# Layer-norm statistics taken tile by tile as rows are finished, in the output, cross and feed-forward phases, with the first group's cross-phase norm moved into the tile loop and a shorter look-ahead in the last down projection

A Trainium2 kernel in raw Bass, reviewed for correctness before it was run.

## The reference

~~~python
import numpy as np
import jax
import jax.numpy as jnp
def _softmax(x, axis=-1):
    return jax.nn.softmax(x, axis=axis)
def _gelu(x):
    return jax.nn.gelu(x, approximate=True)
def _silu(x):
    return jax.nn.silu(x)
def _sigmoid(x):
    return jax.nn.sigmoid(x)
def _layernorm(x, axis=-1, eps=1e-05):
    m = jnp.mean(x, axis=axis, keepdims=True)
    v = jnp.var(x, axis=axis, keepdims=True)
    return (x - m) / jnp.sqrt(v + eps)
def _scatter_add(tgt, idx, src, axis=0):
    return tgt.at[idx].add(src)
def _segment_sum(src, seg, n):
    return jax.ops.segment_sum(src, seg, n)
kernel_name = 'mk_decoder_postln_d1_seqx_r4_c392f3'
def setup_inputs(seed: int=0):
    np.random.seed(seed)
    _w = jnp.asarray
    def _rec_inputs():
        import jax
        import jax.numpy as jnp
        _rk = jax.random.key(seed)
        x = -0.000125 + 0.9999 * jax.random.normal(jax.random.fold_in(_rk, 1), (2, 512, 1024), jnp.float32)
        _lenS = 512 - jax.random.randint(jax.random.fold_in(_rk, 7), (2,), 0, max(1, 512 // 4) + 1, jnp.int32)
        _lenS2 = 1024 - jax.random.randint(jax.random.fold_in(_rk, 8), (2,), 0, max(1, 1024 // 4) + 1, jnp.int32)
        _ctx_4096P = jax.random.normal(jax.random.fold_in(_rk, 11), (2, 16, 1024), jnp.float32)
        _ctx_4096c = jax.random.dirichlet(jax.random.fold_in(_rk, 511), 0.3 * jnp.ones((16,), jnp.float32), (2, 1024))
        _ctx_4096t = jnp.einsum('bsk,bkd->bsd', _ctx_4096c, _ctx_4096P)
        _ctx_4096t = _ctx_4096t * jax.lax.rsqrt(jnp.mean(jnp.square(_ctx_4096t)) + 1e-12) * 0.953939
        ctx_4096 = -5.72187e-05 + 0.999849 * (_ctx_4096t + 0.3 * jax.random.normal(jax.random.fold_in(_rk, 611), (2, 1024, 1024), jnp.float32))
        return (x, ctx_4096)
    x, ctx_4096 = _rec_inputs()
    def _L0_attn_setup():
        import jax, jax.numpy as jnp
        import numpy as np
        EMBED = 1024
        HEADS = 16
        HEAD_DIM = EMBED // HEADS
        ROT = 64
        B, S = (1, 512)
        MASK_VAL = -1000000000.0
        def _rotate_every_two(x):
            r = jnp.stack((x[..., 1::2], x[..., ::2]), axis=-1)
            return r.reshape(x.shape)
        def _fixed_pos_embedding(seq_len, rot_dim):
            inv_freq = 1.0 / 10000.0 ** (jnp.arange(0, rot_dim, 2, dtype=jnp.float32) / rot_dim)
            t = jnp.arange(seq_len, dtype=jnp.float32)
            sinusoid = jnp.einsum('i,j->ij', t, inv_freq)
            return (jnp.sin(sinusoid), jnp.cos(sinusoid))
        def _apply_rotary(x, sin, cos):
            sin = jnp.repeat(sin[None, :, None, :], 2, axis=3)
            cos = jnp.repeat(cos[None, :, None, :], 2, axis=3)
            return x * cos + _rotate_every_two(x) * sin
        key = jax.random.key(seed)
        ks = jax.random.split(key, 5)
        sc = 0.02
        return {'hidden_states': jax.random.normal(ks[0], (B, S, EMBED), jnp.float32), 'Wq': jax.random.normal(ks[1], (EMBED, EMBED), jnp.float32) * sc, 'Wk': jax.random.normal(ks[2], (EMBED, EMBED), jnp.float32) * sc, 'Wv': jax.random.normal(ks[3], (EMBED, EMBED), jnp.float32) * sc, 'Wo': jax.random.normal(ks[4], (EMBED, EMBED), jnp.float32) * sc}
    _L0_attn_all = _L0_attn_setup()
    _L0_attn_in = {k: v for k, v in _L0_attn_all.items() if k in ('Wq', 'Wk', 'Wv', 'Wo')}
    del _L0_attn_all
    def _L0_xattn_setup():
        import jax, jax.numpy as jnp
        import numpy as np
        QMIN = 0.0
        QMAX = 255.0
        def fake_quant(x, scale, zp):
            s = scale.reshape(())
            z = zp.reshape(())
            q = jnp.clip(jnp.round(x / s + z), QMIN, QMAX)
            return (q - z) * s
        key = jax.random.key(seed)
        k1, k2 = jax.random.split(key)
        B, M, K, N = (4, 512, 1024, 1024)
        x1 = jax.random.normal(k1, (B, M, K), dtype=jnp.float32)
        x2 = jax.random.normal(k2, (B, K, N), dtype=jnp.float32)
        x1_scale = jnp.full((1,), 8.0 / 255.0, dtype=jnp.float32)
        x1_zp = jnp.full((1,), 128.0, dtype=jnp.float32)
        x2_scale = jnp.full((1,), 8.0 / 255.0, dtype=jnp.float32)
        x2_zp = jnp.full((1,), 128.0, dtype=jnp.float32)
        return {'x1': x1, 'x2': x2, 'x1_scale': x1_scale, 'x1_zp': x1_zp, 'x2_scale': x2_scale, 'x2_zp': x2_zp}
    _L0_xattn_all = _L0_xattn_setup()
    _L0_xattn_in = {k: v for k, v in _L0_xattn_all.items() if k in ('x1_scale', 'x1_zp', 'x2_scale', 'x2_zp')}
    del _L0_xattn_all
    def _L0_ffn_setup():
        import jax, jax.numpy as jnp
        import numpy as np
        B, S, DM, DFF, R = (4, 256, 1024, 2752, 16)
        BLOCK = 64
        NF4 = jnp.array([-1.0, -0.6961928009986877, -0.5250730514526367, -0.39491748809814453, -0.28444138169288635, -0.18477343022823334, -0.09105003625154495, 0.0, 0.07958029955625534, 0.16093020141124725, 0.2461123019456863, 0.33791524171829224, 0.44070982933044434, 0.5626170039176941, 0.7229568362236023, 1.0], dtype=jnp.float32)
        def dequant4(codes, absmax):
            o, i = codes.shape
            w = NF4[codes].reshape(o, i // BLOCK, BLOCK) * absmax[:, :, None]
            return w.reshape(o, i)
        key = jax.random.key(seed)
        ks = jax.random.split(key, 16)
        x1 = jax.random.normal(ks[0], (B, S, DM), jnp.float32)
        def qw(k1, k2, o, i):
            codes = jax.random.randint(k1, (o, i), 0, 16, dtype=jnp.int32)
            absmax = jax.random.uniform(k2, (o, i // BLOCK), jnp.float32) * 0.02
            return (codes, absmax)
        g_codes, g_absmax = qw(ks[1], ks[2], DFF, DM)
        u_codes, u_absmax = qw(ks[3], ks[4], DFF, DM)
        d_codes, d_absmax = qw(ks[5], ks[6], DM, DFF)
        sc = 0.02
        g_lora_a = jax.random.normal(ks[7], (DM, R), jnp.float32) * sc
        g_lora_b = jax.random.normal(ks[8], (R, DFF), jnp.float32) * sc
        u_lora_a = jax.random.normal(ks[9], (DM, R), jnp.float32) * sc
        u_lora_b = jax.random.normal(ks[10], (R, DFF), jnp.float32) * sc
        d_lora_a = jax.random.normal(ks[11], (DFF, R), jnp.float32) * sc
        d_lora_b = jax.random.normal(ks[12], (R, DM), jnp.float32) * sc
        return dict(x1=x1, g_codes=g_codes, g_absmax=g_absmax, g_lora_a=g_lora_a, g_lora_b=g_lora_b, u_codes=u_codes, u_absmax=u_absmax, u_lora_a=u_lora_a, u_lora_b=u_lora_b, d_codes=d_codes, d_absmax=d_absmax, d_lora_a=d_lora_a, d_lora_b=d_lora_b)
    _L0_ffn_all = _L0_ffn_setup()
    _L0_ffn_in = {k: v for k, v in _L0_ffn_all.items() if k in ('g_codes', 'g_absmax', 'g_lora_a', 'g_lora_b', 'u_codes', 'u_absmax', 'u_lora_a', 'u_lora_b', 'd_codes', 'd_absmax', 'd_lora_a', 'd_lora_b')}
    del _L0_ffn_all
    return {'x': x, 'ctx_4096': ctx_4096, 'L0_attn_Wq': _L0_attn_in['Wq'], 'L0_attn_Wk': _L0_attn_in['Wk'], 'L0_attn_Wv': _L0_attn_in['Wv'], 'L0_attn_Wo': _L0_attn_in['Wo'], 'L0_xattn_x1_scale': _L0_xattn_in['x1_scale'], 'L0_xattn_x1_zp': _L0_xattn_in['x1_zp'], 'L0_xattn_x2_scale': _L0_xattn_in['x2_scale'], 'L0_xattn_x2_zp': _L0_xattn_in['x2_zp'], 'L0_ffn_g_codes': _L0_ffn_in['g_codes'], 'L0_ffn_g_absmax': _L0_ffn_in['g_absmax'], 'L0_ffn_g_lora_a': _L0_ffn_in['g_lora_a'], 'L0_ffn_g_lora_b': _L0_ffn_in['g_lora_b'], 'L0_ffn_u_codes': _L0_ffn_in['u_codes'], 'L0_ffn_u_absmax': _L0_ffn_in['u_absmax'], 'L0_ffn_u_lora_a': _L0_ffn_in['u_lora_a'], 'L0_ffn_u_lora_b': _L0_ffn_in['u_lora_b'], 'L0_ffn_d_codes': _L0_ffn_in['d_codes'], 'L0_ffn_d_absmax': _L0_ffn_in['d_absmax'], 'L0_ffn_d_lora_a': _L0_ffn_in['d_lora_a'], 'L0_ffn_d_lora_b': _L0_ffn_in['d_lora_b']}
def reference(x, ctx_4096, L0_attn_Wq, L0_attn_Wk, L0_attn_Wv, L0_attn_Wo, L0_xattn_x1_scale, L0_xattn_x1_zp, L0_xattn_x2_scale, L0_xattn_x2_zp, L0_ffn_g_codes, L0_ffn_g_absmax, L0_ffn_g_lora_a, L0_ffn_g_lora_b, L0_ffn_u_codes, L0_ffn_u_absmax, L0_ffn_u_lora_a, L0_ffn_u_lora_b, L0_ffn_d_codes, L0_ffn_d_absmax, L0_ffn_d_lora_a, L0_ffn_d_lora_b):
    import jax
    import jax.numpy as jnp
    def _L0_attn_ref(hidden_states, Wq, Wk, Wv, Wo):
        import jax, jax.numpy as jnp
        import numpy as np
        EMBED = 1024
        HEADS = 16
        HEAD_DIM = EMBED // HEADS
        ROT = 64
        B, S = (1, 512)
        MASK_VAL = -1000000000.0
        def _rotate_every_two(x):
            r = jnp.stack((x[..., 1::2], x[..., ::2]), axis=-1)
            return r.reshape(x.shape)
        def _fixed_pos_embedding(seq_len, rot_dim):
            inv_freq = 1.0 / 10000.0 ** (jnp.arange(0, rot_dim, 2, dtype=jnp.float32) / rot_dim)
            t = jnp.arange(seq_len, dtype=jnp.float32)
            sinusoid = jnp.einsum('i,j->ij', t, inv_freq)
            return (jnp.sin(sinusoid), jnp.cos(sinusoid))
        def _apply_rotary(x, sin, cos):
            sin = jnp.repeat(sin[None, :, None, :], 2, axis=3)
            cos = jnp.repeat(cos[None, :, None, :], 2, axis=3)
            return x * cos + _rotate_every_two(x) * sin
        b, s, e = hidden_states.shape
        q = (hidden_states @ Wq).reshape(b, s, HEADS, HEAD_DIM)
        k = (hidden_states @ Wk).reshape(b, s, HEADS, HEAD_DIM)
        v = (hidden_states @ Wv).reshape(b, s, HEADS, HEAD_DIM)
        sin, cos = _fixed_pos_embedding(s, ROT)
        q = jnp.concatenate([_apply_rotary(q[..., :ROT], sin, cos), q[..., ROT:]], axis=-1)
        k = jnp.concatenate([_apply_rotary(k[..., :ROT], sin, cos), k[..., ROT:]], axis=-1)
        q = q.transpose(0, 2, 1, 3)
        k = k.transpose(0, 2, 1, 3)
        v = v.transpose(0, 2, 1, 3)
        logits = jnp.einsum('bhqd,bhkd->bhqk', q, k)
        causal = jnp.tril(jnp.ones((s, s), dtype=bool))[None, None]
        logits = jnp.where(causal, logits, MASK_VAL)
        logits = logits / jnp.sqrt(jnp.float32(HEAD_DIM))
        attn = jax.nn.softmax(logits, axis=-1)
        out = jnp.einsum('bhqk,bhkd->bhqd', attn, v)
        out = out.transpose(0, 2, 1, 3).reshape(b, s, e)
        return out @ Wo
    def _L0_xattn_ref(x1, x2, x1_scale, x1_zp, x2_scale, x2_zp):
        import jax, jax.numpy as jnp
        import numpy as np
        QMIN = 0.0
        QMAX = 255.0
        def fake_quant(x, scale, zp):
            s = scale.reshape(())
            z = zp.reshape(())
            q = jnp.clip(jnp.round(x / s + z), QMIN, QMAX)
            return (q - z) * s
        q1 = fake_quant(x1, x1_scale, x1_zp)
        q2 = fake_quant(x2, x2_scale, x2_zp)
        return jnp.matmul(q1, q2)
    def _L0_ffn_ref(x1, g_codes, g_absmax, g_lora_a, g_lora_b, u_codes, u_absmax, u_lora_a, u_lora_b, d_codes, d_absmax, d_lora_a, d_lora_b):
        import jax, jax.numpy as jnp
        import numpy as np
        B, S, DM, DFF, R = (4, 256, 1024, 2752, 16)
        BLOCK = 64
        NF4 = jnp.array([-1.0, -0.6961928009986877, -0.5250730514526367, -0.39491748809814453, -0.28444138169288635, -0.18477343022823334, -0.09105003625154495, 0.0, 0.07958029955625534, 0.16093020141124725, 0.2461123019456863, 0.33791524171829224, 0.44070982933044434, 0.5626170039176941, 0.7229568362236023, 1.0], dtype=jnp.float32)
        def dequant4(codes, absmax):
            o, i = codes.shape
            w = NF4[codes].reshape(o, i // BLOCK, BLOCK) * absmax[:, :, None]
            return w.reshape(o, i)
        Wg = dequant4(g_codes, g_absmax).T
        Wu = dequant4(u_codes, u_absmax).T
        Wd = dequant4(d_codes, d_absmax).T
        y1 = x1 @ Wg + x1 @ g_lora_a @ g_lora_b
        y2 = x1 @ Wu + x1 @ u_lora_a @ u_lora_b
        x3 = jax.nn.relu(y1) * y2
        y3 = x3 @ Wd + x3 @ d_lora_a @ d_lora_b
        return y3
    x = _layernorm(x + _L0_attn_ref(x, L0_attn_Wq, L0_attn_Wk, L0_attn_Wv, L0_attn_Wo), axis=-1)
    x = _layernorm(x + _L0_xattn_ref(x, ctx_4096, L0_xattn_x1_scale, L0_xattn_x1_zp, L0_xattn_x2_scale, L0_xattn_x2_zp), axis=-1)
    x = _layernorm(x + _L0_ffn_ref(x, L0_ffn_g_codes, L0_ffn_g_absmax, L0_ffn_g_lora_a, L0_ffn_g_lora_b, L0_ffn_u_codes, L0_ffn_u_absmax, L0_ffn_u_lora_a, L0_ffn_u_lora_b, L0_ffn_d_codes, L0_ffn_d_absmax, L0_ffn_d_lora_a, L0_ffn_d_lora_b), axis=-1)
    return x
_drawn_inputs = setup_inputs
def setup_inputs(seed=0):
    import zlib
    import numpy as np
    out = dict(_drawn_inputs(seed))
    spreads = {}
    factors = {'L0_ffn_g_absmax': 8.0,
     'L0_ffn_g_lora_a': 8.0,
     'L0_ffn_g_lora_b': 8.0,
     'L0_ffn_u_absmax': 8.0,
     'L0_ffn_u_lora_a': 8.0,
     'L0_ffn_u_lora_b': 8.0,
     'L0_ffn_d_absmax': 8.0,
     'L0_ffn_d_lora_a': 8.0,
     'L0_ffn_d_lora_b': 8.0}
    for name, (base, spread) in spreads.items():
        noise = np.random.default_rng([zlib.crc32(name.encode()), seed]).standard_normal(out[name].shape)
        drawn = base * np.exp(spread * noise) if base else spread * noise
        out[name] = jnp.asarray(drawn.astype(out[name].dtype))
    for name, factor in factors.items():
        out[name] = (out[name] * factor).astype(out[name].dtype)
    return out
~~~

## The kernel before

This version passed the check below.

Parts that the change does not touch are left out, as marked.

~~~python
from contextlib import ExitStack
import numpy as np
import concourse.bass as bass
from concourse import mybir
ALU = mybir.AluOpType
ACT = mybir.ActivationFunctionType
AX_X = mybir.AxisListType.X
F32 = mybir.dt.float32
F32R = mybir.dt.float32r
BF16 = mybir.dt.bfloat16
I32 = mybir.dt.int32
I16 = mybir.dt.int16
P = 128
BANK = 512
B, S, D = 2, 512, 1024
TOK = B * S
TT = TOK // P
ST = S // P
KT = D // P
HEADS = 16
HD = D // HEADS
PAIRS = HEADS // 2
DFF = 2752
FT = -(-DFF // P)
FP = FT // 2
QB = 64
R = 16
NSRC = 1024
SLOTS = 4
EPS = 1e-5
MASKED = -1e30
ROUND = 1.5 * 2.0 ** 23
QMID = 128.0
# ... lines 34 to 37 left out
LADDER = [(k, -NF4[k] * 4.0 ** k) if k < 7 else (k, NF4[k] * 2.0 ** (5 - 2 * (k - 8))) for k in (1, 3, 5, 8, 10, 12, 14)]
NL = len(LADDER)
def weight_split_slots(ctx, nc, name):
    raw = ctx.enter_context(nc.sbuf_tensor(f"{name}_raw", [P, SLOTS, BANK], F32))
    hi = ctx.enter_context(nc.sbuf_tensor(f"{name}_hi", [P, SLOTS, BANK], F32R))
    lo = ctx.enter_context(nc.sbuf_tensor(f"{name}_lo", [P, SLOTS, BANK], F32R))
    return raw, hi, lo
def three_products(nc, out, a_hi, a_lo, b_hi, b_lo, start, stop):
    nc.tensor.matmul(out, a_hi, b_hi, start=start, stop=False)
    nc.tensor.matmul(out, a_hi, b_lo, start=False, stop=False)
    return nc.tensor.matmul(out, a_lo, b_hi, start=False, stop=stop)
def qkv_phase(nc, act_hi, act_lo, qkv, xT, w_qkv):
    NPASS = 3 * D // BANK
    with ExitStack() as ctx:
        x_raw = ctx.enter_context(nc.sbuf_tensor("x_raw", [P, 2, TOK], F32))
        w_raw, w_hi, w_lo = weight_split_slots(ctx, nc, "w_qkv")
        acc = ctx.enter_context(nc.psum_tensor("qkv_acc", [P, TT, BANK], F32))
        sem = lambda n: ctx.enter_context(nc.semaphore(n))
# ... lines 56 to 88 left out
        def _(act):
# ... lines 90 to 94 left out
            def turn(n, last):
# ... lines 96 to 100 left out
                for t in range(0, TT, 2):
                    act.wait_ge(acc_done, n * TT + (t + 1))
                    nc.scalar.activation(qkv[:, t, bass.ds(n * BANK, BANK)], acc[:, t, :], ACT.Copy
                                         ).then_inc(even_out, 1)
            with act.Fori(0, NPASS - 1) as n:
# ... lines 106 to 108 left out
        def _(dve):
# ... lines 110 to 116 left out
            def turn(n, last):
# ... lines 118 to 122 left out
                for t in range(1, TT, 2):
                    dve.wait_ge(acc_done, n * TT + (t + 1))
                    nc.vector.tensor_copy(qkv[:, t, bass.ds(n * BANK, BANK)], acc[:, t, :]).then_inc(odd_out, 1)
            with dve.Fori(0, NPASS - 1) as n:
                turn(n, False)
# ... lines 128 to 151 left out
def attention_phase(nc, act_hi, act_lo, qkv, ident, ident_r, mask_r, rope):
    UB = 2 + 8 * (PAIRS - 1) + 6
    CR = 2
    with ExitStack() as ctx:
        sb = lambda n, s, d=F32: ctx.enter_context(nc.sbuf_tensor(n, s, d))
        ps = lambda n, s: ctx.enter_context(nc.psum_tensor(n, s, F32))
        sem = lambda n: ctx.enter_context(nc.semaphore(n))
# ... lines 159 to 171 left out
        inv_sum = sb("inv_sum", [P, 2, 2])
        score = ps("score", [P, 2, 2, BANK])
        turned = ps("turned", [P, 2, BANK])
        out_ps = ps("out_ps", [P, ST, 2, P])
        rope_landed = sem("rope_landed")
# ... lines 177 to 195 left out
        LAST = PAIRS - 1
        def is_tile(hp, n):
            return isinstance(hp, int) and hp == n
        def step(b, hp, i):
            return (b * PAIRS + hp) * ST + i
        def tile_units(b, hp, i):
            first = b * UB + 2 + hp * 8
            if i < 2:
                return first + i, [(0, 1)]
            return first + ((2 if is_tile(hp, LAST) else 4) + 2 * (i - 2)), [(0,), (1,)]
        def qk_unit(b, hp, m):
            return b * UB + m if is_tile(hp, 0) else b * UB + 2 + (hp - 1) * 8 + (2 + m)
        def raw(m, b, hp):
            return qkv[:, bass.ds(b * ST, ST), bass.ds(hp * P + m * D, P)]
        def half(ap, e):
            return ap.rearrange("p t (c e) -> p t c e", e=2)[:, :, :, e]
        def tile_bank(i, k, heads):
            bank = turned[:, (i if i < 2 else k) % 2, 0:(i + 1) * len(heads) * P]
            return bank.rearrange("p (j h q) -> p j h q", j=i + 1, h=len(heads))
        def batches(eng, prologue, body):
            with eng.Fori(0, B) as b:
                prologue(b)
                with eng.Fori(0, LAST) as hp:
                    body(b, hp, hp + 1)
                body(b, LAST, None)
        @block.sync
        def _(sp):
# ... lines 223 to 227 left out
        def _(pool):
            pool.wait_ge(rope_landed, 16)
            def by_head(ap):
                return ap.rearrange("p t (h c) -> p t h c", h=2)
            def rotate(b, hp):
                for m in range(2):
# ... lines 234 to 431 left out
                diagonal(b, 0, 0)
                v_lo_part(b, 0)
                diagonal(b, 0, 1)
                probs_lo(b, 0, 0)
                maxima(b, 0, 2)
            def body(b, hp, after):
                probs_lo(b, hp, 1)
                diagonal(b, hp, 2)
                maxima(b, hp, 3)
                if after is not None:
                    qk_lo_part(b, after, 0)
                    qk_lo_part(b, after, 1)
                diagonal(b, hp, 3)
                probs_lo(b, hp, 2)
                if after is not None:
                    maxima(b, after, 0)
                probs_lo(b, hp, 3)
                if after is not None:
                    diagonal(b, after, 0)
                    maxima(b, after, 1)
                    diagonal(b, after, 1)
                    probs_lo(b, after, 0)
                    maxima(b, after, 2)
                out_lo(b, hp)
                if after is not None:
                    v_lo_part(b, after)
            batches(dve, prologue, body)
class Chain:
    def __init__(self, eng, sem):
        self.eng, self.sem, self.count = eng, sem, 0
    def __call__(self, ins):
        ins.then_inc(self.sem, 1)
        self.count += 1
        self.eng.wait_ge(self.sem, self.count)
def row_stats(nc, v, x, stats, mv, tiles):
    for t in tiles:
        for h in range(2):
            last = nc.vector.bn_stats(stats[:, t, h], x[:, t, h * BANK:(h + 1) * BANK])
    v.chain(last)
    for t in tiles:
        last = nc.vector.bn_aggr(mv[:, t], stats[:, t])
    v.chain(last)
def inverse_root(nc, v, mv, rstd, var_ready, root_done, tiles, nth):
    var, root, inv, tmp = (rstd[:, i, tiles.start:tiles.stop] for i in (1, 2, 0, 3))
    nc.vector.tensor_scalar(var, mv[:, tiles.start:tiles.stop, 1], EPS, None, ALU.add).then_inc(var_ready, 1)
    v.eng.wait_ge(root_done, nth)
    v.chain(nc.vector.reciprocal(inv, root))
    v.chain(nc.vector.tensor_tensor(tmp, inv, inv, ALU.mult))
    v.chain(nc.vector.tensor_tensor(tmp, tmp, var, ALU.mult))
    v.chain(nc.vector.tensor_scalar(tmp, tmp, -0.5, 1.5, ALU.mult, ALU.add))
    v.chain(nc.vector.tensor_tensor(inv, inv, tmp, ALU.mult))
GROUPS = [range(0, TT // 2), range(TT // 2, TT)]
def root_on_scalar(nc, act, rstd, var_ready, root_done, tiles, nth):
    act.wait_ge(var_ready, nth)
    c = slice(tiles.start, tiles.stop)
    nc.scalar.activation(rstd[:, 2, c], rstd[:, 1, c], ACT.Sqrt).then_inc(root_done, 1)
class Vec:
    def __init__(self, eng, sem):
        self.eng, self.chain = eng, Chain(eng, sem)
def norm_tensors(ctx, nc, name):
    sb = lambda n, s: ctx.enter_context(nc.sbuf_tensor(f"{name}_{n}", s, F32))
    sem = lambda n: ctx.enter_context(nc.semaphore(f"{name}_{n}"))
    return (sb("stats", [P, TT, 2, 6]), sb("mv", [P, TT, 2]), sb("rstd", [P, 4, TT]),
            sem("chain"), sem("var_ready"), sem("root_done"))
def normalize(nc, out, x, mv, rstd, t):
    return nc.vector.tensor_scalar(out, x, mv[:, t, 0:1], rstd[:, 0, t:t + 1], ALU.subtract, ALU.mult)
def output_phase(nc, act_hi, act_lo, x1, ctx_q, x, w_o, ctx_dram, scales, qc):
    NPASS = D // BANK
    NC = B * KT
    with ExitStack() as ctx:
        w_raw = ctx.enter_context(nc.sbuf_tensor("w_o_raw", [P, SLOTS, BANK], F32))
        w_hi = ctx.enter_context(nc.sbuf_tensor("w_o_hi", [P, KT, BANK], F32R))
        w_lo = ctx.enter_context(nc.sbuf_tensor("w_o_lo", [P, KT, BANK], F32R))
        ctx_raw = ctx.enter_context(nc.sbuf_tensor("ctx_raw", [P, 2, NSRC], F32))
        acc = ctx.enter_context(nc.psum_tensor("o_acc", [P, TT, BANK], F32))
        stats, mv, rstd, chain, var_ready, root_done = norm_tensors(ctx, nc, "ln1")
        sem = lambda n: ctx.enter_context(nc.semaphore(n))
        x_landed = sem("o_x_landed")
# ... lines 510 to 516 left out
        acc_done = sem("o_acc_done")
        acc_out = sem("o_acc_out")
        block = ctx.enter_context(nc.Block())
        units = NPASS * KT
# ... lines 521 to 532 left out
        def _(pool):
            for i, s in enumerate(scales):
                pool.dma_start(qc[:, i:i + 1], s.rearrange("(a n) -> a n", a=1).broadcast_to([P, 1])
                               ).then_inc(scales_landed, 16)
            pool.dma_start(x1[:], x.rearrange("(t p) n -> p t n", p=P)).then_inc(x_landed, 16)
        @block.scalar
        def _(act):
            for u in range(units):
# ... lines 541 to 543 left out
                nc.scalar.activation(w_hi[:, u % KT, :], w_raw[:, u % SLOTS, :], ACT.Copy).then_inc(w_hi_done, 1)
            for g, tiles in enumerate(GROUPS):
                root_on_scalar(nc, act, rstd, var_ready, root_done, tiles, g + 1)
        @block.vector
        def _(dve):
            v = Vec(dve, chain)
            dve.wait_ge(scales_landed, 64)
            v.chain(nc.vector.reciprocal(qc[:, 4:6], qc[:, 0:4:2]))
            v.chain(nc.vector.tensor_scalar(qc[:, 6:8], qc[:, 1:4:2], -1.0, QMID, ALU.mult, ALU.add))
            v.chain(nc.vector.tensor_tensor(qc[:, 8:9], qc[:, 0:1], qc[:, 2:3], ALU.mult))
            def split(u):
                dve.wait_ge(w_hi_done, u + 1)
                nc.vector.tensor_tensor(w_lo[:, u % KT, :], w_raw[:, u % SLOTS, :],
                                        w_hi[:, u % KT, :].bitcast(F32), ALU.subtract).then_inc(w_lo_done, 1)
            def quantize(i):
                dve.wait_ge(ctx_landed[i % 2], 16 * (i // 2 + 1))
                t = ctx_raw[:, i % 2]
                v.chain(nc.vector.tensor_scalar(t, t, qc[:, 5:6], qc[:, 3:4], ALU.mult, ALU.add))
                v.chain(nc.vector.tensor_scalar(t, t, 0.0, 255.0, ALU.max, ALU.min))
                nc.vector.tensor_scalar(ctx_q[:, i], t, ROUND, ROUND + QMID, ALU.add, ALU.subtract
                                        ).then_inc(ctx_done, 1)
            def add_acc(n, t):
                dve.wait_ge(acc_done, n * TT + t + 1)
                o = x1[:, t, n * BANK:(n + 1) * BANK]
                nc.vector.tensor_tensor(o, o, acc[:, t, :], ALU.add).then_inc(acc_out, 1)
            for u in range(KT):
                split(u)
                if u >= SLOTS:
                    quantize(u - SLOTS)
            dve.wait_ge(x_landed, 16)
            for t in range(TT):
                add_acc(0, t)
            for u in range(KT, units):
                split(u)
                quantize(u - SLOTS)
            for i in range(units - SLOTS, NC):
                quantize(i)
            for g, tiles in enumerate(GROUPS):
                for t in tiles:
                    add_acc(1, t)
                dve.wait_ge(acc_out, TT + tiles.stop)
                row_stats(nc, v, x1, stats, mv, tiles)
                inverse_root(nc, v, mv, rstd, var_ready, root_done, tiles, g + 1)
                for t in tiles:
                    last = normalize(nc, x1[:, t], x1[:, t], mv, rstd, t)
            v.chain(last)
        @block.tensor
        def _(pe):
            def product(n, kt, t):
                rows = slice(t * P, (t + 1) * P)
                return three_products(nc, acc[:, t, :], act_hi[:, kt, rows], act_lo[:, kt, rows],
                                      w_hi[:, kt, :], w_lo[:, kt, :], kt == 0, kt == KT - 1)
            for kt in range(KT):
                pe.wait_ge(w_lo_done, kt + 1)
                for t in range(TT):
                    last = product(0, kt, t)
                    if kt == KT - 1:
                        last.then_inc(acc_done, 1)
                if kt == KT - 1:
                    pe.wait_ge(acc_done, TT)
                    pe.sem_inc(w_used, 1)
                else:
                    last.then_inc(w_used, 1)
            for kt in range(KT):
                pe.wait_ge(w_lo_done, KT + kt + 1)
                for t in GROUPS[0]:
                    if kt == 0:
                        pe.wait_ge(acc_out, t + 1)
                    last = product(1, kt, t)
                    if kt == KT - 1:
                        last.then_inc(acc_done, 1)
            for t in GROUPS[1]:
                pe.wait_ge(acc_out, t + 1)
                for kt in range(KT):
                    last = product(1, kt, t)
                last.then_inc(acc_done, 1)
def cross_phase(nc, x1, ctx_q, qc, ident, ident_b):
    with ExitStack() as ctx:
        sb = lambda n, s, d=F32: ctx.enter_context(nc.sbuf_tensor(n, s, d))
        sem = lambda n: ctx.enter_context(nc.semaphore(n))
# ... lines 624 to 631 left out
        mid_sum = sb("mid_sum", [P, 1])
        stats, mv, rstd, chain, var_ready, root_done = norm_tensors(ctx, nc, "ln2")
        acc = ctx.enter_context(nc.psum_tensor("x_acc", [P, 2, D], F32))
        turned = ctx.enter_context(nc.psum_tensor("q_turned", [P, 2, KT, P], BF16))
# ... lines 636 to 643 left out
        acc_done = sem("x_acc_done")
        acc_out = sem("x_acc_out")
        block = ctx.enter_context(nc.Block())
        def product(pe, t):
            pe.wait_ge(q_copied, t + 1)
            pe.wait_ge(col_out, 2)
            if t >= 2:
                pe.wait_ge(acc_out, t - 1)
            b = t // ST
            for n in range(2):
                for kt in range(KT):
                    last = nc.tensor.matmul(acc[:, t % 2, n * BANK:(n + 1) * BANK], q1T[:, kt, t * P:(t + 1) * P],
                                            ctx_q[:, b * KT + kt, n * BANK:(n + 1) * BANK],
                                            start=kt == 0, stop=kt == KT - 1)
            last.then_inc(acc_done, 1)
# ... lines 659 to 662 left out
        def _(pe):
            pe.wait_ge(ones_set, 1)
            for b in range(B):
                for n in range(2):
                    for kt in range(KT):
                        last = nc.tensor.matmul(acc[:, b, n * BANK:(n + 1) * BANK], ones[:],
                                                ctx_q[:, b * KT + kt, n * BANK:(n + 1) * BANK],
                                                start=kt == 0, stop=kt == KT - 1)
                last.then_inc(col_done, 1)
# ... lines 672 to 682 left out
        def _(act):
            def scale_x(t):
                if t >= 2:
                    act.wait_ge(q_done, t - 1)
                nc.scalar.activation(xq[:, t % 2], x1[:, t], ACT.Identity, scale=qc[:, 4:5]).then_inc(scaled, 1)
            def shift(t):
                act.wait_ge(clamped, t + 1)
# ... lines 690 to 696 left out
            for t in range(TT):
                if t + 2 < TT:
                    scale_x(t + 2)
                if t + 1 < TT:
                    shift(t + 1)
                act.wait_ge(q_turned, t + 1)
                nc.scalar.activation(q1T[:, :, t * P:(t + 1) * P], turned[:, t % 2], ACT.Copy).then_inc(q_copied, 1)
            for g, tiles in enumerate(GROUPS):
                root_on_scalar(nc, act, rstd, var_ready, root_done, tiles, g + 1)
        @block.vector
        def _(dve):
            v = Vec(dve, chain)
            for b in range(B):
                dve.wait_ge(col_done, b + 1)
                nc.vector.tensor_scalar(col_term[:, b], acc[:, b], qc[:, 6:7], None, ALU.mult).then_inc(col_out, 1)
            v.chain(nc.vector.tensor_scalar(mid_sum[:], qc[:, 6:7], float(D), None, ALU.mult))
            def quantize(t):
                s = t % 2
                dve.wait_ge(scaled, t + 1)
                v.chain(nc.vector.tensor_scalar(xq[:, s], xq[:, s], qc[:, 1:2], ROUND, ALU.add, ALU.add))
                nc.vector.tensor_scalar(xq[:, s], xq[:, s], ROUND, ROUND + 255.0, ALU.max, ALU.min
                                        ).then_inc(clamped, 1)
            def finish(t):
                dve.wait_ge(q_done, t + 1)
                v.chain(nc.vector.tensor_scalar(row_term[:, t:t + 1], row_sum[:, t:t + 1], mid_sum[:, 0:1],
                                                qc[:, 7:8], ALU.add, ALU.mult))
                dve.wait_ge(acc_done, t + 1)
                y = tmp[:, t % 2]
                nc.vector.scalar_tensor_tensor(out=y, in0=acc[:, t % 2], scalar=row_term[:, t:t + 1],
                                               in1=col_term[:, t // ST], op0=ALU.add, op1=ALU.add
                                               ).then_inc(acc_out, 1)
                dve.wait_ge(acc_out, t + 1)
                v.chain(nc.vector.scalar_tensor_tensor(out=x1[:, t], in0=y, scalar=qc[:, 8:9], in1=x1[:, t],
                                                       op0=ALU.mult, op1=ALU.add))
            def norm(g):
                tiles = GROUPS[g]
                row_stats(nc, v, x1, stats, mv, tiles)
                inverse_root(nc, v, mv, rstd, var_ready, root_done, tiles, g + 1)
                for t in tiles:
                    last = normalize(nc, x1[:, t], x1[:, t], mv, rstd, t)
                return last
            dve.wait_ge(col_out, 2)
            quantize(0)
            for t in range(1, TT):
                quantize(t)
                if t >= 2:
                    finish(t - 2)
            finish(TT - 2)
            norm(0)
            finish(TT - 1)
            v.chain(norm(1))
def ffn_phase(nc, act_hi, act_lo, y, ident, codes, scales, lora_a, lora_b, d_lora_a, d_lora_b, out):
    R2, R6 = 2 * R, 6 * R
    W = D
    ST2 = 2 * NL
    C = 2
    LAST = FP - 1
    with ExitStack() as ctx:
        sb = lambda n, s, d=F32: ctx.enter_context(nc.sbuf_tensor(n, s, d))
        ps = lambda n, s: ctx.enter_context(nc.psum_tensor(n, s, F32))
        sem = lambda n: ctx.enter_context(nc.semaphore(n))
        code = sb("code", [P, 2, W], I32)
        neg = sb("neg", [P, 2, W], I16)
        pos = sb("pos", [P, 2, W], I16)
        term = sb("term", [P, 2, 2, W])
        value = sb("value", [P, 2, W])
        weight = sb("weight", [P, 2, W])
        gu_hi = sb("gu_hi", [P, 4, KT, P], F32R)
        gu_lo = sb("gu_lo", [P, 4, KT, P], F32R)
        d_w = sb("d_w", [P, 2, D])
        h = sb("h", [P, 2, TOK])
        b_raw = sb("b_raw", [R6, 2, 2 * P])
        b_split = sb("b_split", [R6, 2, 2 * P], F32R)
        ad_now = sb("ad_now", [P, 2, 2 * R])
        zero = sb("ffn_zero", [P, TT * 2 * R])
        lora_t = sb("lora_t", [R6, TOK], F32R)
        a_raw = sb("a_raw", [P, KT, R2])
        a_split = sb("a_split", [P, KT, 2 * R2], F32R)
        g_ps = ps("g_ps", [P, TOK])
        u_ps = ps("u_ps", [P, TOK])
        y_ps = ps("y_ps", [P, 2, BANK])
        td_ps = ps("td_ps", [P, TT, R2])
        stats, mv, rstd, ln_chain, var_ready, root_done = norm_tensors(ctx, nc, "ln3")
        turned = [t[:].rearrange("p (k n) -> p k n", k=KT) for t in (g_ps, u_ps)]
        t_ps = y_ps[0:2 * R2].rearrange("p a n -> p (a n)")
# ... lines 782 to 786 left out
        bd_split = gu_hi[0:R6, 0].rearrange("p k n -> p (k n)")
        last_banks = [y_ps[:, 0], y_ps[:, 1], g_ps[:, 0:BANK], g_ps[:, BANK:2 * BANK]]
        td_done = sem("td_done")
        td_rows_done = sem("td_rows_done")
# ... lines 791 to 828 left out
        y_done = sem("y_done")
        y_added = sem("y_added")
        d_used = sem("d_used")
        block = ctx.enter_context(nc.Block())
# ... lines 833 to 836 left out
        def _(sp):
            for s in (g_done, u_done, relu_done, h_done, y_done, y_added, d_used):
                sp.sem_inc(s, C)
            def load_codes(n, a):
# ... lines 841 to 863 left out
            turn(0, range(3))
            with sp.Fori(1, LAST) as p:
                turn(p, range(3))
            turn(LAST, range(2))
            sp.wait_ge(step_done, FP * 3 * ST2)
            sp.dma_start(bd_raw, d_lora_b).then_inc(bd_landed, 16)
# ... lines 870 to 894 left out
        def _(act):
# ... lines 896 to 959 left out
            make_terms(0, 2)
            with act.Fori(0, LAST) as p:
                make_ladders(p + 1, 0)
                make_terms(p + 1, 0)
# ... lines 964 to 967 left out
            nc.scalar.activation(bd_split, bd_raw, ACT.Copy).then_inc(bd_hi_done, 1)
            relu(LAST, 1)
            act.wait_ge(td_done, 1)
            act.wait_ge(step_done, FP * 3 * ST2)
            nc.scalar.activation(td_rows, td_ps[:], ACT.Copy).then_inc(td_rows_done, 1)
            act.wait_ge(td_turned_done, 1)
            for g in range(2):
                nc.scalar.activation(td[g * R2:(g + 1) * R2, :], td_turned, ACT.Copy).then_inc(td_hi_done, 1)
            for g, tiles in enumerate(GROUPS):
                root_on_scalar(nc, act, rstd, var_ready, root_done, tiles, g + 1)
        @block.vector
        def _(dve):
# ... lines 980 to 990 left out
            def add_y(p, i):
                wait(dve, y_done, p * (2 * TT) + (i + 1 + C))
                o = y[:, i // 2, (i % 2) * BANK:(i % 2 + 1) * BANK]
                nc.vector.tensor_tensor(o, o, y_ps[:, i % 2], ALU.add).then_inc(y_added, 1)
            def chain(p, d, turn=False, y_of=None, y_after=None):
                duo = p * 3 + d
# ... lines 997 to 1031 left out
            Y_FIRST = 9
            Y_NEXT = ST2 + 2 + 2 - Y_FIRST
# ... lines 1034 to 1047 left out
            chain(0, 1)
            fix_pos(0, 2)
            split_lo(0, 2)
            split_lo(0, 3)
            chain(0, 2)
            with dve.Fori(0, LAST) as p:
                make_h(p, 0)
                fix_pos(p + 1, 0)
                chain(p + 1, 0)
                fix_pos(p + 1, 1)
                split_lo(p + 1, 0)
                split_lo(p + 1, 1)
                make_h(p, 1)
                chain(p + 1, 1, y_of=p, y_after=Y_FIRST)
                fix_pos(p + 1, 2)
                for k in (2, 3):
                    split_lo(p + 1, k)
                    add_y(p, Y_NEXT - 4 + k)
                chain(p + 1, 2, y_of=p, y_after=-Y_NEXT)
            make_h(LAST, 0)
            dve.wait_ge(bd_hi_done, 1)
            low = slice(R2, 2 * R2)
            nc.vector.tensor_tensor(bd_split[low], bd_raw[low], bd_split[low].bitcast(F32), ALU.subtract
                                    ).then_inc(bd_lo_done, 1)
            make_h(LAST, 1)
            dve.wait_ge(td_hi_done, 2)
            nc.vector.tensor_tensor(td[2 * R2:3 * R2, :], td_turned, td[0:R2, :].bitcast(F32), ALU.subtract
                                    ).then_inc(td_lo_done, 1)
            v = Vec(dve, ln_chain)
            for g, tiles in enumerate(GROUPS):
                for i in range(2 * tiles.start, 2 * tiles.stop):
                    dve.wait_ge(y_done, LAST * (2 * TT) + (i + 1 + C))
                    o = y[:, i // 2, (i % 2) * BANK:(i % 2 + 1) * BANK]
                    nc.vector.tensor_tensor(o, o, last_banks[i % 4], ALU.add).then_inc(y_added, 1)
                dve.wait_ge(y_added, LAST * (2 * TT) + 2 * tiles.stop + C)
                row_stats(nc, v, y, stats, mv, tiles)
                inverse_root(nc, v, mv, rstd, var_ready, root_done, tiles, g + 1)
                for t in tiles:
                    normalize(nc, y[:, t], y[:, t], mv, rstd, t).then_inc(out_ready, 1)
        @block.tensor
        def _(pe):
            halves = [slice(n * BANK, (n + 1) * BANK) for n in range(2)]
            td_flat = td_ps[:].rearrange("p t r -> p (t r)")
            for t in range(TT):
                if t >= 2:
                    pe.wait_ge(x_lo_done, t - 1)
                for kt in range(KT):
                    last = nc.tensor.transpose(turned[t % 2][:, kt], y[:, t, kt * P:(kt + 1) * P], ident[:])
                last.then_inc(turned_done, 1)
            pe.wait_ge(x_lo_done, TT)
            pe.wait_ge(a_lo_done, 1)
            for c in halves:
                for kt in range(KT):
                    both = dict(out=t_ps[:, c], lhsT=a_split[:, kt], rhs=act_hi[:, kt, c])
                    if kt == 0:
                        nc.tensor.matmul(**both, start=True, stop=False)
                    nc.tensor.matmul(t_ps[0:R2, c], a_split[:, kt, 0:R2], act_lo[:, kt, c], start=False,
                                     stop=False, skip_group_check=True)
                    if kt:
                        last = nc.tensor.matmul(**both, start=False, stop=kt == KT - 1)
            last.then_inc(t_done, 1)
            pe.wait_ge(zero_set, 1)
            nc.tensor.matmul(td_flat, zero[:, 0:P], zero[:], start=True, stop=False)
            def up(p, e, g):
                k = 2 * e + (0 if g else 1)
                wait(pe, w_lo_done, p * 4 + (k + 1))
                wait(pe, relu_done if g else h_done, p * 2 + (e + C))
                out = g_ps if g else u_ps
                for c in halves:
                    for kt in range(KT):
# ... lines 1118 to 1126 left out
            def down(p):
# ... lines 1128 to 1130 left out
                for i in range(2 * TT):
                    wait(pe, y_added, p * (2 * TT) + (i - 1 + C))
                    t, n = slice(i // 2 * P, (i // 2 + 1) * P), halves[i % 2]
                    for e in range(2):
                        if i % 2:
                            nc.tensor.matmul(td_ps[:, i // 2], h[:, e, t], ad_now[:, e], start=False, stop=False,
                                             skip_group_check=True)
                        last = nc.tensor.matmul(y_ps[:, i % 2], h[:, e, t], d_w[:, e, n], start=e == 0, stop=e == 1)
                    last.then_inc(y_done, 1)
                wait(pe, y_done, p * (2 * TT) + (2 * TT + C))
                pe.sem_inc(d_used, 1)
            up(0, 0, True)
            with pe.Fori(0, LAST) as p:
                up(p, 0, False)
                up(p, 1, True)
                up(p, 1, False)
                up(p + 1, 0, True)
                down(p)
            up(LAST, 0, False)
            up(LAST, 1, True)
            up(LAST, 1, False)
            wait(pe, h_done, FP * 2 + C)
            wait(pe, ad_ready, FP * 16)
            for t in range(TT):
                for e in range(2):
                    nc.tensor.matmul(td_ps[:, t], h[:, e, t * P:(t + 1) * P], ad_now[:, e], start=False, stop=False,
                                     skip_group_check=True)
            nc.tensor.matmul(td_flat, zero[:, 0:P], zero[:], start=False, stop=True).then_inc(td_done, 1)
            wait(pe, w_ready, FP * 6)
            def last_down(i):
                wait(pe, y_added, LAST * (2 * TT) + (max(i - 3, 0) + C))
                for e in range(2):
                    nc.tensor.matmul(last_banks[i % 4], h[:, e, i // 2 * P:(i // 2 + 1) * P], d_w[:, e, halves[i % 2]],
                                     start=e == 0, stop=False)
            last_down(0)
            pe.wait_ge(td_rows_done, 1)
            for t in range(TT):
                last = nc.tensor.transpose(td_turned[:, t * P:(t + 1) * P], td_rows[:, t], ident[:])
            last.then_inc(td_turned_done, 1)
            for i in range(1, 4):
                last_down(i)
            pe.wait_ge(bd_lo_done, 1)
            pe.wait_ge(td_lo_done, 1)
            for i in range(2 * TT):
                nc.tensor.matmul(last_banks[i % 4], td[:, i // 2 * P:(i // 2 + 1) * P], bd_split[:, halves[i % 2]],
                                 start=False, stop=True).then_inc(y_done, 1)
                if i + 4 < 2 * TT:
                    last_down(i + 4)
def constants_phase(nc, ident, ident_b, ident_r, mask_r):
    with nc.semaphore("const_step") as step, nc.sbuf_tensor("mask", [P, P], F32) as mask, nc.Block() as block:
        @block.gpsimd
        def _(pool):
            nc.gpsimd.memset(ident[:], 0.0).then_inc(step, 1)
            nc.gpsimd.memset(mask[:], 0.0).then_inc(step, 1)
            pool.wait_ge(step, 2)
            nc.gpsimd.affine_select(out=ident[:], in_=ident[:], compare_op=ALU.not_equal, fill=1.0, base=0,
                                    pattern=[[-1, P]], channel_multiplier=1).then_inc(step, 1)
            nc.gpsimd.affine_select(out=mask[:], in_=mask[:], compare_op=ALU.is_ge, fill=MASKED, base=0,
                                    pattern=[[-1, P]], channel_multiplier=1).then_inc(step, 1)
            pool.wait_ge(step, 4)
            nc.gpsimd.tensor_copy(ident_b[:], ident[:])
            nc.gpsimd.tensor_copy(ident_r[:], ident[:])
            nc.gpsimd.tensor_copy(mask_r[:], mask[:])
def program(nc, xT, x, w_qkv, w_o, ctx_dram, rope, s1, z1, s2, z2, codes, scales, gu_lora_a, gu_lora_b, d_lora_a,
            d_lora_b, out):
    with ExitStack() as ctx:
        sb = lambda n, s, d=F32: ctx.enter_context(nc.sbuf_tensor(n, s, d))
        act_hi = sb("act_hi", [P, KT, TOK], F32R)
        act_lo = sb("act_lo", [P, KT, TOK], F32R)
        ident = sb("ident", [P, P])
        ident_b = sb("ident_b", [P, P], BF16)
        with nc.sbuf_tensor("ident_r", [P, P], F32R) as ident_r, nc.sbuf_tensor("mask_r", [P, P], F32R) as mask_r:
            constants_phase(nc, ident, ident_b, ident_r, mask_r)
            with nc.sbuf_tensor("qkv", [P, TT, 3 * D], F32) as qkv:
                qkv_phase(nc, act_hi, act_lo, qkv, xT, w_qkv)
                attention_phase(nc, act_hi, act_lo, qkv, ident, ident_r, mask_r, rope)
        x1 = sb("x1", [P, TT, D])
        with nc.sbuf_tensor("ctx_q", [P, B * KT, NSRC], BF16) as ctx_q, nc.sbuf_tensor("qc", [P, 16], F32) as qc:
            output_phase(nc, act_hi, act_lo, x1, ctx_q, x, w_o, ctx_dram, (s1, z1, s2, z2), qc)
            cross_phase(nc, x1, ctx_q, qc, ident, ident_b)
        ffn_phase(nc, act_hi, act_lo, x1, ident, codes, scales, gu_lora_a, gu_lora_b, d_lora_a, d_lora_b, out)
def rope_table():
    inv = (1.0 / 10000.0 ** (np.arange(0, HD, 2, dtype=np.float32) / HD)).astype(np.float32)
    ang = np.arange(S, dtype=np.float32)[:, None] * inv[None]
    cs = np.stack([np.cos(ang), np.sin(ang)]).astype(np.float32)
    cs = np.repeat(cs, 2, axis=2)
    return cs.reshape(2, ST, P, HD).transpose(2, 0, 1, 3)
def kernel(**inputs):
    import concourse.bacc as _bacc
# ... lines 1220 to 1224 left out
    def tiles(w):
        return w.reshape(KT, P, -1, BANK).transpose(2, 0, 1, 3).reshape(-1, P, BANK)
    def up_codes(c):
        c = np.pad(c, ((0, pad), (0, 0))).reshape(FT, P, KT, P)
        return c.transpose(0, 3, 2, 1).reshape(FT, P, D)
    def up_scales(a):
        a = np.pad(a, ((0, pad), (0, 0))).reshape(FT, P, KT, 2)
        return a.transpose(3, 0, 2, 1).reshape(2, FT, D)
    def pairs(gu_d):
        gt, ut, dt = (a.reshape(FP, 2, *a.shape[1:]) for a in gu_d)
        return np.stack([gt[:, 0], ut[:, 0], gt[:, 1], ut[:, 1], dt[:, 0], dt[:, 1]], axis=1).reshape(6 * FP, *gt.shape[2:])
    codes = pairs([up_codes(f["g_codes"]), up_codes(f["u_codes"]),
                   np.pad(f["d_codes"], ((0, 0), (0, pad))).reshape(D, FT, P).transpose(1, 2, 0)])
# ... lines 1238 to 1262 left out
    args = [nc.dram_tensor(k, v.shape, mybir.dt.from_np(v.dtype), kind="ExternalInput").ap() for k, v in arrays.items()]
    out = nc.dram_tensor("out", (TOK, D), F32, kind="ExternalOutput").ap()
    program(nc, *args, out)
    r = _run(nc, [arrays], core_ids=[0])
    return r.results[0]["out"].reshape(B, S, D)
~~~

## The change

The three layer norms used to run all `bn_stats` of a group in one burst after the group's last add. This version issues each tile's two `bn_stats` right after the add that completes the tile, so the statistics fill time in which VectorE would wait for matmuls, and only `bn_aggr`, the root and the normalization remain at the end of the group. In the cross phase the first group is normalized as soon as its fourth tile is finished, inside the tile loop. In the feed-forward tail, TensorE prepares the next down products three banks ahead instead of four, so that it waits on an older add.

~~~diff
--- before.py
+++ after.py
@@ -462,12 +462,11 @@
     def __call__(self, ins):
         ins.then_inc(self.sem, 1)
         self.count += 1
         self.eng.wait_ge(self.sem, self.count)
-def row_stats(nc, v, x, stats, mv, tiles):
-    for t in tiles:
-        for h in range(2):
-            last = nc.vector.bn_stats(stats[:, t, h], x[:, t, h * BANK:(h + 1) * BANK])
+def half_stats(nc, x, stats, t, h):
+    return nc.vector.bn_stats(stats[:, t, h], x[:, t, h * BANK:(h + 1) * BANK])
+def row_stats(nc, v, last, stats, mv, tiles):
     v.chain(last)
     for t in tiles:
         last = nc.vector.bn_aggr(mv[:, t], stats[:, t])
     v.chain(last)
@@ -580,10 +579,12 @@
                 quantize(i)
             for g, tiles in enumerate(GROUPS):
                 for t in tiles:
                     add_acc(1, t)
-                dve.wait_ge(acc_out, TT + tiles.stop)
-                row_stats(nc, v, x1, stats, mv, tiles)
+                    half_stats(nc, x1, stats, t, 0)
+                    dve.wait_ge(acc_out, TT + t + 1)
+                    last = half_stats(nc, x1, stats, t, 1)
+                row_stats(nc, v, last, stats, mv, tiles)
                 inverse_root(nc, v, mv, rstd, var_ready, root_done, tiles, g + 1)
                 for t in tiles:
                     last = normalize(nc, x1[:, t], x1[:, t], mv, rstd, t)
             v.chain(last)
@@ -727,11 +728,14 @@
                                                ).then_inc(acc_out, 1)
                 dve.wait_ge(acc_out, t + 1)
                 v.chain(nc.vector.scalar_tensor_tensor(out=x1[:, t], in0=y, scalar=qc[:, 8:9], in1=x1[:, t],
                                                        op0=ALU.mult, op1=ALU.add))
-            def norm(g):
+                for h in range(2):
+                    last = half_stats(nc, x1, stats, t, h)
+                return last
+            def norm(g, last):
                 tiles = GROUPS[g]
-                row_stats(nc, v, x1, stats, mv, tiles)
+                row_stats(nc, v, last, stats, mv, tiles)
                 inverse_root(nc, v, mv, rstd, var_ready, root_done, tiles, g + 1)
                 for t in tiles:
                     last = normalize(nc, x1[:, t], x1[:, t], mv, rstd, t)
                 return last
@@ -739,13 +743,13 @@
             quantize(0)
             for t in range(1, TT):
                 quantize(t)
                 if t >= 2:
-                    finish(t - 2)
+                    last = finish(t - 2)
+                    if t - 2 == GROUPS[0][-1]:
+                        norm(0, last)
             finish(TT - 2)
-            norm(0)
-            finish(TT - 1)
-            v.chain(norm(1))
+            v.chain(norm(1, finish(TT - 1)))
 def ffn_phase(nc, act_hi, act_lo, y, ident, codes, scales, lora_a, lora_b, d_lora_a, d_lora_b, out):
     R2, R6 = 2 * R, 6 * R
     W = D
     ST2 = 2 * NL
@@ -1078,10 +1082,13 @@
                 for i in range(2 * tiles.start, 2 * tiles.stop):
                     dve.wait_ge(y_done, LAST * (2 * TT) + (i + 1 + C))
                     o = y[:, i // 2, (i % 2) * BANK:(i % 2 + 1) * BANK]
                     nc.vector.tensor_tensor(o, o, last_banks[i % 4], ALU.add).then_inc(y_added, 1)
-                dve.wait_ge(y_added, LAST * (2 * TT) + 2 * tiles.stop + C)
-                row_stats(nc, v, y, stats, mv, tiles)
+                    if i % 2:
+                        half_stats(nc, y, stats, i // 2, 0)
+                        dve.wait_ge(y_added, LAST * (2 * TT) + (i + 1) + C)
+                        last = half_stats(nc, y, stats, i // 2, 1)
+                row_stats(nc, v, last, stats, mv, tiles)
                 inverse_root(nc, v, mv, rstd, var_ready, root_done, tiles, g + 1)
                 for t in tiles:
                     normalize(nc, y[:, t], y[:, t], mv, rstd, t).then_inc(out_ready, 1)
         @block.tensor
@@ -1166,17 +1173,17 @@
             pe.wait_ge(td_rows_done, 1)
             for t in range(TT):
                 last = nc.tensor.transpose(td_turned[:, t * P:(t + 1) * P], td_rows[:, t], ident[:])
             last.then_inc(td_turned_done, 1)
-            for i in range(1, 4):
+            for i in range(1, 3):
                 last_down(i)
             pe.wait_ge(bd_lo_done, 1)
             pe.wait_ge(td_lo_done, 1)
             for i in range(2 * TT):
                 nc.tensor.matmul(last_banks[i % 4], td[:, i // 2 * P:(i // 2 + 1) * P], bd_split[:, halves[i % 2]],
                                  start=False, stop=True).then_inc(y_done, 1)
-                if i + 4 < 2 * TT:
-                    last_down(i + 4)
+                if i + 3 < 2 * TT:
+                    last_down(i + 3)
 def constants_phase(nc, ident, ident_b, ident_r, mask_r):
     with nc.semaphore("const_step") as step, nc.sbuf_tensor("mask", [P, P], F32) as mask, nc.Block() as block:
         @block.gpsimd
         def _(pool):
~~~

## The check

The check is the build for the chip, then a run in the instruction-level simulator with its race detector on. The run must end, and the outputs must be finite and agree with the reference within bounds. The ways it can end:

A. it passes
B. a data race: two accesses to the same memory (SBUF, PSUM or DRAM) that nothing orders, a PSUM bank conflict among them
C. a semaphore race: a wait that different increments can meet, or an increment or clear that is not ordered with a wait and can change what the wait sees
D. deadlock or hang: instructions wait on each other for ever, whether the build finds the cycle, the simulator stops, or the run times out
E. NaN or inf turns up in an output or on the way
F. wrong values: finite, but they differ from the reference by more than the check allows
G. a read of memory that was never written or still holds another tile's data, or an access out of bounds
H. the build refuses the kernel: no space, an operand or instruction that the hardware rules do not allow, or a check of the builder such as low-precision accumulation
I. the chip stops the program with an error

## The review, before the run

**Output phase.**
- `half_stats(..., t, 0)` reads the half of `x1` written by `add_acc(0, t)`. No wait on `acc_out` stands directly before it. Every `add_acc(0, *)` is followed by `quantize` calls whose `v.chain` waits for a later VectorE instruction.
- The second half is guarded by `dve.wait_ge(acc_out, TT + t + 1)`, which is exactly the increment of `add_acc(1, t)`.
- `last` is the group's final `bn_stats`, so `v.chain(last)` covers all of `stats` before `bn_aggr`.
- VectorE waits for the root after all its quantizing. ScalarE's `units` loop needs nothing that VectorE produces later. Safe.

**Cross phase, data.** `finish` chains the write of `x1[:, t]` before the two `bn_stats`. Groups use disjoint columns of `stats`, `mv` and `rstd`. ScalarE's `scale_x(t)` read of `x1[:, t]` precedes the overwrite through `scaled`, `clamped` and `q_done`. Safe.

**Cross phase, engine order.** This place deserves the least trust. `GROUPS[0]` is `range(0, 4)`, so `t - 2 == GROUPS[0][-1]` is true at t = 5. VectorE has then run `quantize(0)` to `quantize(5)`, so `clamped` is 6. It enters `norm(0, last)`, and `inverse_root` increments `var_ready` and stops at `v.eng.wait_ge(root_done, nth)` with nth = 1.

The only producer of this `root_done` is `root_on_scalar`. In ScalarE's program it stands after the whole `for t in range(TT)` loop, and the change does not touch that program. ScalarE's steps are:
- Trip t = 3: `scale_x(5)`, `shift(4)`, copy of tile 3. VectorE has what it needs for `quantize(5)` and `finish(3)`.
- Trip t = 4: `scale_x(6)`, then `shift(5)` waits for `clamped` ≥ 6, which is met.
- Trip t = 5: `scale_x(7)`, then `shift(6)` runs `act.wait_ge(clamped, t + 1)`, that is `clamped` ≥ 7.

The seventh increment comes from `quantize(6)`, which VectorE issues only at t = 6, after `norm(0)` returns. VectorE waits for `root_done`, and ScalarE waits for `clamped` before it can reach the root. Neither can move, and no third engine increments either semaphore.

The old order had `norm(0)` after `finish(TT - 2)`. All eight `quantize` calls were already issued, so ScalarE could drain its loop. Moving the norm forward on VectorE needed the matching `root_on_scalar` moved into ScalarE's loop, before the `shift(6)` wait. Each engine follows its own instruction stream, as the Trainium skill's "Trainium Architecture — The Big Picture" states, so nothing lets the root overtake the blocked wait.

**Feed-forward tail.**
- Bank reuse holds: `last_down(i + 3)` writes bank (i − 1) % 4 after `y_added` ≥ i + C, so add i − 1 has finished reading it.
- All 16 products are still started once: 0, then 1 and 2, then 3 to 15.
- One doubtful spot is `half_stats(nc, y, stats, i // 2, 0)`. It reads the half written by add i − 1 with only add i between them. With look-ahead three, `y_done` for i implies only adds up to i − 2, whereas look-ahead four implied add i − 1 too. A strict detector could call this a same-engine read after write. It lies in a later phase than the cycle above, so the run should not reach it.

**Shapes and numerics.** `bn_stats` sees the same 512-column halves, and the arithmetic is unchanged. No new memory is allocated.

Chances: A 2%, B 3%, C 1%, D 92%, E 0.5%, F 0.5%, G 0.5%, H 0.3%, I 0.2%.
Forecast: D.

## The result

The version deadlocked.

~~~text
DeadlockException: Deadlock detected!
simulate(): machine quiescent with 17 timeline(s) still parked — deadlock:
  core 0 I-2692: parked on SemWait { wait: SyncWait { sync_type: semaphore, id: 158, ant_name: Some("q_done"), wait_mode: sem_ge_imm, wait_value: Some(7), wait_reg: None }, receive_overhead_ns: 12 }
  core 0 I-2811: parked on SemWait { wait: SyncWait { sync_type: semaphore, id: 154, ant_name: Some("q_clamped"), wait_mode: sem_ge_imm, wait_value: Some(7), wait_reg: None }, receive_overhead_ns: 4 }
  core 0 I-2907: parked on SemWait { wait: SyncWait { sync_type: semaphore, id: 152, ant_name: Some("ln2_root_done"), wait_mode: sem_ge_imm, wait_value: Some(1), wait_reg: None }, receive_overhead_ns: 7 }
  core 0 I-2909: parked on DeviceAcquire { device: Engine { engine: DVE, component: WAIT_STAGE }, role: OTHER, parts: DeviceParts { mask: 65535, mode: 0 } }
  core 0 I-2911: parked on DeviceAcquire { device: Engine { engine: DVE, component: WAIT_STAGE }, role: OTHER, parts: DeviceParts { mask: 65535, mode: 0 } }
  core 0 I-2913: parked on DeviceAcquire { device: Engine { engine: DVE, component: WAIT_STAGE }, role: OTHER, parts: DeviceParts { mask: 65535, mode: 0 } }
  core 0 I-2915: parked on DeviceAcquire { device: Engine { engine: DVE, component: WAIT_STAGE }, role: OTHER, parts: DeviceParts { mask: 65535, mode: 0 } }
  core 0 I-2917: parked on DeviceAcquire { device: Engine { engine: DVE, component: WAIT_STAGE }, role: OTHER, parts: DeviceParts { mask: 65535, mode: 0 } }
  core 0 I-2918: parked on DeviceAcquire { device: Engine { engine: DVE, component: WAIT_STAGE }, role: OTHER, parts: DeviceParts { mask: 65535, mode: 0 } }
  core 0 I-2919: parked on DeviceAcquire { device: Engine { engine: DVE, component: WAIT_STAGE }, role: OTHER, parts: DeviceParts { mask: 65535, mode: 0 } }
  core 0 I-2920: parked on DeviceAcquire { device: Engine { engine: DVE, component: WAIT_STAGE }, role: OTHER, parts: DeviceParts { mask: 65535, mode: 0 } }
  core 0 I-3003: parked on SemWait { wait: SyncWait { sync_type: semaphore, id: 97, ant_name: Some("barrier_Pool_Activation_PE_DVE_SP_release"), wait_mode: sem_ge_imm, wait_value: Some(1), wait_reg: None }, receive_overhead_ns: 0 }
  core 0 I-3005: parked on SemWait { wait: SyncWait { sync_type: semaphore, id: 96, ant_name: Some("barrier_Pool_Activation_PE_DVE_SP_gather"), wait_mode: sem_ge_imm,
~~~

## The repair

A later version passed the same check. Against the failing version:

~~~diff
--- before.py
+++ after.py
@@ -692,24 +692,25 @@
                     act.wait_ge(q_turned, t - 1)
                 nc.scalar.activation(q1[:, t % 2], xq[:, t % 2], ACT.Copy, bias=-(ROUND + QMID),
                                      accum_out=row_sum[:, t:t + 1]).then_inc(q_done, 1)
             scale_x(0)
             scale_x(1)
             shift(0)
             for t in range(TT):
                 if t + 2 < TT:
                     scale_x(t + 2)
+                if t == TT // 2 + 1:
+                    root_on_scalar(nc, act, rstd, var_ready, root_done, GROUPS[0], 1)
                 if t + 1 < TT:
                     shift(t + 1)
                 act.wait_ge(q_turned, t + 1)
                 nc.scalar.activation(q1T[:, :, t * P:(t + 1) * P], turned[:, t % 2], ACT.Copy).then_inc(q_copied, 1)
-            for g, tiles in enumerate(GROUPS):
-                root_on_scalar(nc, act, rstd, var_ready, root_done, tiles, g + 1)
+            root_on_scalar(nc, act, rstd, var_ready, root_done, GROUPS[1], 2)
         @block.vector
         def _(dve):
             v = Vec(dve, chain)
             for b in range(B):
                 dve.wait_ge(col_done, b + 1)
                 nc.vector.tensor_scalar(col_term[:, b], acc[:, b], qc[:, 6:7], None, ALU.mult).then_inc(col_out, 1)
             v.chain(nc.vector.tensor_scalar(mid_sum[:], qc[:, 6:7], float(D), None, ALU.mult))
             def quantize(t):
                 s = t % 2
@@ -1078,18 +1079,19 @@
             nc.vector.tensor_tensor(td[2 * R2:3 * R2, :], td_turned, td[0:R2, :].bitcast(F32), ALU.subtract
                                     ).then_inc(td_lo_done, 1)
             v = Vec(dve, ln_chain)
             for g, tiles in enumerate(GROUPS):
                 for i in range(2 * tiles.start, 2 * tiles.stop):
                     dve.wait_ge(y_done, LAST * (2 * TT) + (i + 1 + C))
                     o = y[:, i // 2, (i % 2) * BANK:(i % 2 + 1) * BANK]
                     nc.vector.tensor_tensor(o, o, last_banks[i % 4], ALU.add).then_inc(y_added, 1)
                     if i % 2:
+                        dve.wait_ge(y_added, LAST * (2 * TT) + i + C)
                         half_stats(nc, y, stats, i // 2, 0)
                         dve.wait_ge(y_added, LAST * (2 * TT) + (i + 1) + C)
                         last = half_stats(nc, y, stats, i // 2, 1)
                 row_stats(nc, v, last, stats, mv, tiles)
                 inverse_root(nc, v, mv, rstd, var_ready, root_done, tiles, g + 1)
                 for t in tiles:
                     normalize(nc, y[:, t], y[:, t], mv, rstd, t).then_inc(out_ready, 1)
         @block.tensor
         def _(pe):
~~~

## Which parts matter

Each of these was run through the same check:

- only the part of the repair at lines 701 to 701 (from `if t + 1 < TT:`) of the failing version: read memory that it had not written, or went out of bounds ("RuntimeError: Attempt to read data for sbuf tensor ln2_rstd (id: 53) accessed memory that's potentially conflicting with /   - ctx_raw (line 504, ")
- only the part of the repair at lines 705 to 706 (from `for g, tiles in enumerate(GROUPS):`) of the failing version: deadlocked, as before
- only the part of the repair at lines 1087 to 1087 (from `half_stats(nc, y, stats, i // 2, 0)`) of the failing version: deadlocked, as before
- the repair without its part at lines 701 to 701 (from `if t + 1 < TT:`) of the failing version: deadlocked, as before
- the repair without its part at lines 705 to 706 (from `for g, tiles in enumerate(GROUPS):`) of the failing version: read memory that it had not written, or went out of bounds ("RuntimeError: Attempt to read data for sbuf tensor ln2_rstd (id: 53) accessed memory that's potentially conflicting with /   - ctx_raw (line 504, ")
- the repair without its part at lines 1087 to 1087 (from `half_stats(nc, y, stats, i // 2, 0)`) of the failing version: failed with a data race ("RaceCondition: Single-core race (core 0) / READ(x1) without proper synchronization with prior op WRITE(x1) which is DVE instruction #1560, but this READ is only synchronized with DVE instructions through #1559. / Prior Instruction I-4370 : DVE TensorTensor wait:S[y_done]>=163 out=[dt.float32@x1_set:[[8192, 128], [1, 512]]] in=[dt.float32@x1_set:[[8192, 128], [1, 512]], dt.float32@y_ps_set:[[1024, 128], [1, 512]]] op=AluOpType.add  update:S[y_added]++1")

## Why

The fault is a cross-engine ordering cycle in the cross phase. The change moved the first group's norm forward on VectorE and left ScalarE's program as it was.

**VectorE, in code order.** `GROUPS[0]` is `range(0, 4)`, so `if t - 2 == GROUPS[0][-1]:` is true at t = 5.
- By then `quantize(0)` to `quantize(5)` have been issued, and they supply six increments of `clamped`.
- `finish(3)` follows, then `norm(0, last)`. Inside it `inverse_root` increments `var_ready` and reaches `v.eng.wait_ge(root_done, nth)` with nth = 1.
- `quantize(6)`, which carries the seventh increment of `clamped`, stands after that wait, at t = 6.

**ScalarE, in code order.**
- In trip 5 come `scale_x(7)` and then `shift(6)`, which begins with `act.wait_ge(clamped, t + 1)`, that is 7.
- Behind it stand the copy of tile 5, trips 6 and 7, and only then the loop that calls `root_on_scalar`, which increments `root_done`.

VectorE therefore waits for a root that stands behind ScalarE's wait, and ScalarE waits for a `quantize` that stands behind VectorE's wait. The log shows both: `ln2_root_done` with wait value 1 and `q_clamped` with wait value 7. The entries on the DVE `WAIT_STAGE` are VectorE instructions queued behind the first wait. The wait on `q_done` for 7 is a consequence, because `shift(6)` makes the seventh increment. It is probably TensorE in lines left out, but the log names no engine for that entry. The barrier waits follow from engines that never finish.

**What the repair does.**
- The part at line 701 puts the group-0 root in trip `TT // 2 + 1` = 5, before `shift(6)`. Everything `norm(0)` needs, up to the copy of tile 3, precedes it on ScalarE.
- The part at lines 705 to 706 removes the second call for group 0 and keeps the one for group 1.

The runs show that both are needed. With only line 701 the deadlock goes, but the run stops on a read of `ln2_rstd`. The old loop then runs the group-0 root again and raises `root_done` to 2 too early. VectorE's wait for 2 passes, and its `reciprocal` can read the group-1 root before it is written. That reading of the message is inferred, but it fits. With only lines 705 to 706 the early root is missing and the deadlock stays. Together they cure the cycle: the repair without line 1087 gets past the cross phase.

**A second fault behind the first.** The part at line 1087 has nothing to do with the deadlock; alone it leaves it in place. Without it the otherwise repaired kernel fails with a data race on `x1`, which the feed-forward phase calls `y`. The prior write waits for `y_done` ≥ 163. With `LAST` = 10, `2 * TT` = 16 and `C` = 2, the wait value is 160 + i + 1 + 2, so i = 0.
- The read is the half-0 `bn_stats` at i = 1.
- With four banks of look-ahead, `y_done` for add i implied, for i from 1 to 12, that add i − 1 had finished, because `last_down(i + 3)` had waited for it. With three, for i up to 13, it implies only adds up to i − 2. At i = 13 and i = 15 the latest such wait is that of `last_down(15)`, which covers adds up to 11 under either look-ahead.
- The new wait `LAST * (2 * TT) + i + C` is met exactly when adds 0 to i − 1 have completed, so it orders the read.

The statistics refactor in the output phase and the look-ahead of three banks are in the passing version unchanged.

Whether either fault could also be cured by putting `norm(0)` back after `finish(TT - 2)`, or the look-ahead back to four, was not run. By the printed waits, a look-ahead of four alone would still leave the half-0 reads at i = 13 and i = 15 unordered.

## On a chip

The deadlock would hang a chip as well: each of the two engines runs its own in-order program and nothing else printed raises the two semaphores, and the Trainium skill's "Debugging Trainium Hangs" lists unsatisfiable semaphore waits as a cause of kernel hangs. The hidden race is less certain: the Trainium skill's "VectorE: DVE Perf Modes" reports stale same-engine reads without a semaphore, but also that one intervening VectorE op removed them, and here add i stands between.

## The review in hindsight

The review was right in letter, place and mechanism. The deciding step was to lay out ScalarE's trips beside VectorE's and count: `clamped` is 6 when VectorE stops, and `shift(6)` needs 7 before ScalarE can reach the root loop. The log shows that wait for 7 on `q_clamped`, and the wait for 1 on `ln2_root_done` that the review named. It also named the cure that the repair uses, the root moved into ScalarE's loop before `shift(6)`.

On the feed-forward tail it worked out the loss of ordering correctly for i up to 12 ("only adds up to i − 2") and judged that the cycle would come first. The run without line 1087 confirmed the race. The review left it at "A strict detector could call this", where its own arithmetic already showed that the `y_done` wait does not order the read.

One statement reached past the printed code: "no third engine increments either semaphore" was not checkable for the lines left out, though the log bears it out.

## What to carry to other kernels

When a step that waits for another engine is moved earlier in one engine's program, find the producer in the other engine's program and check what that producer now stands behind. Write both orders side by side with the semaphore values at the moved wait. When the producer is moved to match, remove its old call too, since a second increment can let a later wait pass early. When a read is moved ahead of the wait that ordered it, or look-ahead is shortened, recheck which wait orders each read, the last iterations included.
